# A change to a kernel

A Trainium2 kernel in raw Bass. Each change is traced through the code before it is run; then its result is given, and at the end why.

## The inputs

From the reference program:

~~~python
kernel_name = 'mk_flamingo_gated_d2_seqx_r8_ea58e5'
~~~

The reference program's inputs, by name, type and shape:

~~~text
x: float32 [64, 64, 256]
ctx_2048: float32 [64, 64, 256]
g_xattn: float32 [2]
g_ffn: float32 [2]
L0_xattn_gamma: float32 []
L0_ffn_w1: float32 [1024, 256]
L0_ffn_w2: float32 [256, 1024]
L1_xattn_decay: float32 []
L1_xattn_W_in: float32 [256, 256]
L1_xattn_b_in: float32 [256]
L1_xattn_W_out: float32 [256, 256]
L1_xattn_b_out: float32 [256]
L1_xattn_gamma: float32 [256]
L1_xattn_beta: float32 [256]
L1_ffn_Wg: float32 [8, 256]
L1_ffn_W1: float32 [896, 256]
L1_ffn_W2: float32 [256, 896]
L1_ffn_W3: float32 [896, 256]
L1_ffn_A1: float32 [8, 32, 256]
L1_ffn_B1: float32 [8, 896, 32]
L1_ffn_A2: float32 [8, 32, 896]
L1_ffn_B2: float32 [8, 256, 32]
L1_ffn_A3: float32 [8, 32, 256]
L1_ffn_B3: float32 [8, 896, 32]
~~~

## The kernel

This version passes the check below. Parts that the changes do not touch are left out, as marked.

~~~python
from contextlib import ExitStack
import concourse.bass as bass
from concourse import mybir
ALU = mybir.AluOpType
ACT = mybir.ActivationFunctionType
AX = mybir.AxisListType
BF16 = mybir.dt.bfloat16
F32 = mybir.dt.float32
U32 = mybir.dt.uint32
P = 128
NB, S, D = 64, 64, 256
TILES = NB * S // P
# ... lines 13 to 27 left out
def at_least(eng, sem, value):
    if value > 0:
        eng.wait_ge(sem, value)
# ... lines 31 to 36 left out
def attention(nc, t, ctx):
    with ExitStack():
        sem = t["att"]
        def sb(name, shape, dt=F32):
            return ctx.enter_context(nc.sbuf_tensor(name, shape, dt))
# ... lines 42 to 92 left out
        def sync(sp):
# ... lines 94 to 97 left out
            def load_values(j):
                at_least(sp, sem("v_copied"), 2 * j)
# ... lines 100 to 108 left out
            def load_pack(T):
                u, s = T % 2, T % SLOTS
                sp.wait_ge(sem(f"parts_out{u}"), 32 * (T // 2 + 1))
                at_least(sp, sem("s2_head"), PER_TILE * (T - SLOTS + 1))
# ... lines 113 to 126 left out
            def store_pv(j):
# ... lines 128 to 134 left out
                at_least(sp, sem("inverse"), j - 1)
# ... lines 136 to 145 left out
            def load_ratio(j):
                u = j % 2
                sp.wait_ge(sem(f"pv_out{u}"), 32 * (j // 2 + 1))
                at_least(sp, sem("x_done"), j)
# ... lines 150 to 187 left out
        def gpsimd(pool):
# ... lines 189 to 206 left out
            def rate(T):
                u = T % 2
                pool.wait_ge(sem("mean_var"), T + 1)
                at_least(pool, sem("z"), T - 1)
# ... lines 211 to 222 left out
            def split_maxima(T):
                flat = neg_max[:, T % 2, :, :, :].rearrange("p b h m -> p b (h m)")
                pool.wait_ge(sem("max_done"), HEADS * (T + 1))
                at_least(pool, sem("neg_turned"), T)
                nc.gpsimd.tensor_copy(neg_parts[:, :, 0, :], flat).then_inc(sem("neg_parts"), 1)
                pool.wait_ge(sem("neg_parts"), 2 * T + 1)
                nc.gpsimd.tensor_tensor(neg_parts[:, :, 1, :], flat, neg_parts[:, :, 0, :], ALU.subtract
                                        ).then_inc(sem("neg_parts"), 1)
            def copy_values(T):
# ... lines 232 to 234 left out
                at_least(pool, sem("pv_done"), 4 * (T - 1))
# ... lines 236 to 275 left out
        def scalar(act):
            def normalize(T):
                act.wait_ge(sem("rate"), 3 * T + 3)
                rows_in(act, T)
                at_least(act, sem("parts"), 2 * T)
                nc.scalar.activation(z[:, :], x[:, T, :], ACT.Identity, scale=rstd[:, T % 2, 1:2], bias=rstd[:, T % 2, 2:3]
                                     ).then_inc(sem("z"), 1)
            def copy_maxima(T):
# ... lines 284 to 286 left out
                if T == TOTALS:
                    nc.scalar.copy(t["total"][:, :], s2[:, place_of_maxima[T] % 3, 480:482]).then_inc(prep("total"), 1)
                bank = s2[0:64, place_of_maxima[T] % 3, 0:64].bitcast(BF16)
                nc.scalar.copy(neg_rows[:, T % 2, :], bank).then_inc(sem("neg_rows"), 1)
            def copy_pv(U):
# ... lines 292 to 297 left out
                nc.scalar.copy(pv_sb[:, j % 2, u, T % 2, :], pv[:, u, :]).then_inc(sem("pv_sb"), 1)
# ... lines 299 to 307 left out
            for i in range(HEADS_ALL):
                m, at = divmod(i, PER_TILE)
                act.wait_ge(sem("s2_head"), i + 1)
                if i % 4 == 0:
                    at_least(act, sem("pv_done"), i // 4 - PROBS // 4 + 1)
# ... lines 313 to 324 left out
        def vector(dve):
            def statistics(T):
                rows_in(dve, T)
                at_least(dve, sem("mean_var"), T)
                nc.vector.bn_stats(stat6[:, :], x[:, T, :]).then_inc(sem("stats"), 1)
                dve.wait_ge(sem("stats"), T + 1)
                at_least(dve, sem("rate"), 3 * (T - 1))
# ... lines 332 to 351 left out
            for n in range(HEADS_ALL // 2):
# ... lines 353 to 355 left out
                if p == 0:
                    at_least(dve, sem("neg_parts"), 2 * T - 2)
# ... lines 358 to 367 left out
                    nc.vector.tensor_reduce(t["part"][:, j:j + 1], t["nat"][("w1", "w2")[j]][:, :, :], AX.XY, ALU.add,
                                            apply_absolute_value=True).then_inc(prep("wsum"), 1)
            return invert
        def tensor(pe):
            pe.wait_ge(sem("identb"), 1)
            def step(i):
                j, r = i + LEAD, None
                if j < HEADS_ALL:
# ... lines 376 to 380 left out
                    if b1 == 0:
                        at_least(pe, sem("max_done"), n - 1)
# ... lines 383 to 387 left out
                        pe.wait_ge(sem(f"neg_in{T % 2}"), 32 * (T // 2 + 1))
                    wait_for_place(pe, r)
                for k in range(2):
                    if i >= 0:
                        last = nc.tensor.matmul(s2[:, r % 3, k * D:(k + 1) * D], second[rows2, 1, k * P:(k + 1) * P],
                                                second[rows2, 0, :], start=True, stop=True)
                        if k == 1:
                            last.then_inc(sem("s2_head"), 1)
                    if j < HEADS_ALL:
                        last = nc.tensor.matmul(s1[:, 2 * (n % 2) + b1, k * D:(k + 1) * D],
                                                first[rows1, 0, k * P:(k + 1) * P], first[rows1, 1, :], start=True, stop=True)
                        if b1 == k == 1:
                            last.then_inc(sem("s1_done"), 1)
            def turn_maxima(T):
                pe.wait_ge(sem("neg_parts"), 2 * T + 2)
                wait_for_place(pe, place_of_maxima[T])
                if T == TOTALS:
                    pe.wait_ge(prep("wsum"), 2)
                    for j in range(2):
                        nc.tensor.matmul(s2[:, place_of_maxima[T] % 3, 480 + j:481 + j], t["ones"][:, :], t["part"][:, j:j + 1],
                                         start=True, stop=True)
                nc.tensor.transpose(s2[0:64, place_of_maxima[T] % 3, 0:64].bitcast(BF16),
                                    neg_parts[:, :, :, :].rearrange("p b i c -> p (b i c)"), identb[:, :]
                                    ).then_inc(sem("neg_turned"), 1)
            def values(k, a):
                T, q = divmod(k, 4)
                u, g = divmod(q, 2)
                if a == 0:
                    pe.wait_ge(sem("exp_done"), 4 * k + 4)
                    if q == 0:
                        pe.wait_ge(sem("v_copied"), T + 1)
                    if g == 0:
                        at_least(pe, sem("pv_sb"), 2 * T + u)
                for e in range(2):
                    for b in range(2):
                        h, j = 4 * e + 2 * g + u, 2 * b + e
                        last = nc.tensor.matmul(pv[32 * j:32 * j + 32, u, :], vT[:, T % 2, a, b, h, :],
                                                probs[:, (4 * k + 2 * e + b) % PROBS, a, :],
                                                start=(g == a == 0), stop=(g == a == 1), skip_group_check=True)
                if a == 1:
                    last.then_inc(sem("pv_done"), 1)
            def heads(start, end):
                for i in range(start, end):
                    if i < HEADS_ALL:
                        step(i)
                    if (i + 19) % PER_TILE == 0 and 0 <= (i + 19) // PER_TILE < TILES:
                        turn_maxima((i + 19) // PER_TILE)
                    for g, a, after in ((0, 0, 7), (0, 1, 9), (1, 0, 10), (1, 1, 12)):
                        U, off = divmod(i - after, 8)
                        if off == 0 and 0 <= U < FOURS // 2:
                            values(2 * U + g, a)
            return heads
        return {"sync": sync, "gpsimd": gpsimd, "scalar": scalar, "vector": vector, "tensor": tensor}
CT = 4
CHUNKS = TILES // CT
N = CT * P
# ... lines 444 to 450 stand in the diff
    "a_ps": 4, "a_hi": 4, "a_lo": 4, "a_masked": 8, "f0": 7, "fd": 7, "silu": 14, "gated": 14, "weighted": 14,
    "mixed": 7, "g1_hi": 7, "gc_hi": 7, "g1_lo": 7, "gc_lo": 7, "p_ps": 4, "p_read": 4, "m_hi": 2, "m_lo": 2,
    "dve_main": 2, "down": 4, "out_sb": 4, "stored": 16,
}
def tokens(nc, t, ctx):
    with ExitStack():
        sem, att, prep = t["tok"], t["att"], t["prep"]
        nat = t["nat"]
        def sb(name, shape, dt=F32):
            return ctx.enter_context(nc.sbuf_tensor(name, shape, dt))
        def need(eng, name, c, k):
            at_least(eng, sem(name), c * PER[name] + k)
        xres, identb, ident = t["x"], t["identb"], t["ident"]
        st6 = sb("st6", [P, CT, 6])
        mv = sb("mv", [P, CT, 2])
        sm = sb("sm", [P, 17, CT])
        powers = sb("exponents", [P, 3, CT])
        d4 = sb("d4", [P, CT, D])
        xq = sb("xq", [P, CT, D], BF16)
        xqT = sb("xqT", [P, 2, N], BF16)
# ... lines 471 to 477 stand in the diff
        y4 = d4
        xT_hi, xT_lo, mask, rw_rows = t["xT_hi"], t["xT_lo"], t["mask"], t["rw_rows"]
        logits = sb("logits", [P, CT, E])
        top = sb("top", [P, CT, 8])
        top_i = sb("top_i", [P, CT, 8], U32)
        top_f = sb("top_f", [P, CT, 2])
        experts = sb("experts", [P, CT, E])
        onehot = sb("onehot", [P, CT, E])
        rw = sb("rw", [P, CT, 2])
        rw_rest = sb("rw_rest", [P, CT, 2])
        gpack = sb("gpack", [P, CT, 32], BF16)
        gT = sb("gT", [32, N], BF16)
        sel = sb("sel", [32, 6, P], BF16)
        sel_ones = y2[0:32, 0, :].bitcast(BF16).rearrange("p (a b) -> p a b", b=P)
        taken = [0]
        def main(size):
            taken[0] += size
            return t["main"][:, taken[0] - size:taken[0]]
        def halves(n):
            return main(n * N // 2).bitcast(BF16).rearrange("p (a b) -> p a b", b=N)
        a_hi, a_lo = halves(4), halves(4)
        am = main(4 * 2 * 2 * N // 2).bitcast(BF16).rearrange("p (q s b n) -> p q s b n", q=4, s=2, b=2)
        sil, gated, w0, w1, wc = (main(2 * N).rearrange("p (a b) -> p a b", b=N) for _ in range(5))
        g1_hi, g1_lo, gc_hi, gc_lo = (halves(FT) for _ in range(4))
        pm = [sil[:, 0, :], sil[:, 1, :], gated[:, 0, :]]
        m_hi, m_lo = a_hi, a_lo
        out_sb = wc[:, :, :].rearrange("p a (b d) -> p (a b) d", d=D)
        X, Y = t["bank"][:, 0:4, :], t["bank"][:, 4:8, :]
        Y0b = Y[:, 0, :].bitcast(BF16)
        Y3b = Y[:, 3, :].bitcast(BF16)
        BANKS = (2, 3, 0, 1)
        SCALES = (10, 16)
        ORDER = [(0, 0)] + [o for f in range(1, FT) for o in ((f, 0), (f - 1, 1))] + [(FT - 1, 1)]
        AT = {o: n for n, o in enumerate(ORDER)}
        def xrow(c, j):
            return xres[:, c * CT + j, :]
        def xchunk(c):
            return xres[:, c * CT:(c + 1) * CT, :].rearrange("p a l -> p (a l)")
        def xchunk4(c):
            return xres[:, c * CT:(c + 1) * CT, :]
        def flat(ap):
            return ap.rearrange("p a b -> p (a b)")
        SPLIT = ("W1", "A1", "A3", "W3", "B1", "B3", "B2", "W2", "A2")
        wide, ones, tmp = (t[n] for n in ("wide", "ones", "tmp"))
        kvs, kvsT, uT, bcol, brow = (t[n] for n in ("z", "kvsT", "uT", "bcol", "brow"))
        SUMMARIES = ((t["rest"], 8), (t["summ"], NB))
        KVS, S_OUT = (X[:, 1, 0:D], X[:, 2, 0:D]), (X[:, 1, D:2 * D], X[:, 2, D:2 * D])
        def kvsT_out(k, m):
            return X[:, 0, 128 * k + 64 * m:128 * k + 64 * m + SUMMARIES[k][1]]
        def u_out(k, m):
            return X[:, 0, 256 + 128 * k + 64 * m:256 + 128 * k + 64 * m + SUMMARIES[k][1]]
        def constants(pool):
            consts = sem("consts")
            nc.gpsimd.memset(sel_ones[:, :, :], 1.0).then_inc(consts, 1)
            nc.gpsimd.memset(gpack[:, :, :], 0.0).then_inc(consts, 1)
            nc.gpsimd.iota(top_i[:, :, :], pattern=[[0, CT], [1, E]], base=0, channel_multiplier=0).then_inc(consts, 1)
# ... lines 534 to 553 left out
                count[0] += 1
                ins.then_inc(prep("decay"), 1)
                dve.wait_ge(prep("decay"), count[0])
            V.memset(t["ones"][:, :], 1.0).then_inc(prep("ones"), 1)
            link(V.memset(t["unit"][:, :], 1.0))
            link(V.memset(wide[:, :], 0.0))
            dve.wait_ge(att("expd"), 1)
            link(V.tensor_scalar(tmp[:, 1:2], t["expd"][:, :], 1.0, None, ALU.add))
            link(V.reciprocal(tmp[:, 2:3], tmp[:, 1:2]))
            link(V.tensor_scalar(t["decays"][:, :], t["unit"][:, :], tmp[:, 2:3], None, ALU.mult))
            link(V.tensor_tensor_scan(t["decays"][:, :], t["decays"][:, :], t["unit"][:, :], 0.0, ALU.mult, ALU.add))
            link(V.tensor_reduce(tmp[:, 3:4], t["decays"][:, :], AX.X, ALU.add))
            link(V.tensor_scalar(tmp[:, 4:5], tmp[:, 3:4], 1.0 / S, None, ALU.mult))
            dve.wait_ge(prep("in_last"), 16)
            for b in range(2):
                link(V.tensor_tensor(powers[:, b, :], powers[:, b, :], t["decays"][:, :], ALU.mult))
            link(V.tensor_reduce(tmp[:, 5:7], powers[:, :, :], AX.X, ALU.add))
            V.tensor_scalar(wide[:, 62:64], tmp[:, 5:7], 1.0 / S, None, ALU.mult).then_inc(prep("wide"), 1)
        t["decayed"] = decayed
        heads_of = attention(nc, t, ctx)
        block = ctx.enter_context(nc.Block())
        def run(step):
            for c in range(CHUNKS - 2):
                step(c, c + 1, c + 2)
            step(CHUNKS - 2, CHUNKS - 1, None)
            step(CHUNKS - 1, None, None)
        @block.sync
        def _(sp):
            store_inverse, load_ratio, store_pv = heads_of["sync"](sp)
            def load(n):
                sp.dma_start(nat[n][:, :, :], t[n + "_dram"]).then_inc(prep("in_" + n), 16)
            def store_summaries(k, first, end):
                sp.wait_ge(prep("summ"), k + 1)
                sp.dma_start(t["summ_dram"][first:end], SUMMARIES[k][0][first:end, :].unsqueeze(1).to_broadcast(
                    [end - first, HEADS, D])).then_inc(prep("summ_out"), 16)
            def summaries(e):
                need(sp, "hq", e, CT)
                for j in range(CT):
                    src = t["summ_dram"][(e * CT + j) * 2:(e * CT + j) * 2 + 2, :, :].rearrange("b h l -> (b h) l")
                    sp.dma_start(summ[:, j, :], src.unsqueeze(0).to_broadcast([DH, 2 * HEADS, D])).then_inc(sem("summ_in"), 16)
            LAST = TILES // 2 - 1
            sp.wait_ge(prep("ternary"), 2)
            for n in ("W1", "W3", "A1"):
                load(n)
            store_inverse(LAST - 1)
            load_ratio(LAST - 1)
            sp.wait_ge(att("pv_done"), HEADS_ALL // 4)
            for n in ("A3", "B1", "B3"):
                load(n)
            store_pv(LAST)
            store_summaries(0, 0, 8)
            sp.wait_ge(prep("summ_out"), 16)
            summaries(0)
            sp.wait_ge(prep("kvs"), 2)
            load("W2")
            load("A2")
            store_inverse(LAST)
# ... lines 611 to 618 stand in the diff
                    sp.dma_start(t["out_dram"][:, c * CT:(c + 1) * CT, :], out_sb[:, :, :]).then_inc(sem("stored"), 16)
                else:
                    for j in range(CT):
                        need(sp, "out_sb", c, j + 1)
                        sp.dma_start(t["out_dram"][:, c * CT + j, :], out_sb[:, j, :]).then_inc(sem("stored"), 16)
            run(step)
            sp.wait_ge(sem("stored"), 16 * (CHUNKS - 1 + CT))
        @block.gpsimd
        def _(pool):
            gain, add, copy_values = heads_of["gpsimd"](pool)
            def rstd(c, mv_name, name, k, count="pool_pre", shift=False):
                need(pool, mv_name, c, 1)
                nc.gpsimd.tensor_scalar(sm[:, 1, :], mv[:, :, 1], EPS, 1.0, ALU.add, ALU.mult).then_inc(sem(count), 1)
                if shift:
                    nc.gpsimd.tensor_scalar(sm[:, 2, :], mv[:, :, 0], -1.0, 1.0, ALU.mult, ALU.mult).then_inc(sem(count), 1)
                    k += 1
                need(pool, count, c, k)
                nc.gpsimd.tensor_tensor(sm[:, 0, :], sm[:, 1, :], powers[:, 0, :], ALU.pow
                                        ).then_inc(sem(count if shift else name), 1)
                if shift:
                    need(pool, count, c, k + 1)
                    nc.gpsimd.tensor_tensor(sm[:, 1, :], sm[:, 2, :], sm[:, 0, :], ALU.mult).then_inc(sem(name), 1)
            def weigh(c, o):
                f, slot = ORDER[o]
                need(pool, "gated", c, o + 1)
                if slot == 0:
                    need(pool, "mixed", c, max(f - 1, 0))
                    nc.gpsimd.tensor_tensor(w0[:, f % 2, :], gated[:, o % 2, :], rw_rows[:, 0, :], ALU.mult
                                            ).then_inc(sem("weighted"), 1)
                else:
                    need(pool, "g1_lo", c, max(f - 1, 0))
                    nc.gpsimd.tensor_tensor(w1[:, f % 2, :], gated[:, o % 2, :], rw_rows[:, 1, :], ALU.mult
                                            ).then_inc(sem("weighted"), 1)
                    need(pool, "weighted", c, o + 1)
                    need(pool, "gc_lo", c, max(f - 1, 0))
                    if f == 0:
                        need(pool, "stored", c, 0)
                    nc.gpsimd.tensor_tensor(wc[:, f % 2, :], w0[:, f % 2, :], w1[:, f % 2, :], ALU.add
                                            ).then_inc(sem("mixed"), 1)
            def begin_rate(c):
                need(pool, "mv1", c, 1)
                nc.gpsimd.tensor_tensor(sm[:, 2, :], mv[:, :, 1], powers[:, 1, :], ALU.pow).then_inc(sem("pool_begin"), 1)
                need(pool, "pool_begin", c, 1)
                rstd(c, "mv1", "pow1", 2, "pool_begin")
            def begin_rounded(c):
                need(pool, "q_in", c, 1)
                need(pool, "xqT_ps", c, 0)
                nc.gpsimd.tensor_scalar(flat(xq[:, :, :]), flat(d4[:, :, :]), -ROUND, 1.0, ALU.add, ALU.mult
# ... lines 667 to 673 stand in the diff
                if c is not None:
                    need(pool, "spread", c, 6)
                    if c == 0:
                        add(TILES // 2 - 1)
                    weigh(c, 0)
                for s in range(1, FT):
                    if e is not None and s <= 4:
                        hidden_rounded(e, s - 1)
                    if e is not None and s == 5:
                        need(pool, "ssq", e, 4)
                        nc.gpsimd.tensor_tensor(sm[:, 9, :], sm[:, 8, :], powers[:, 1, :], ALU.pow
                                                ).then_inc(sem("norm2"), 1)
                    if c is not None:
                        weigh(c, 2 * s - 1)
                    if g is not None and s == 4:
                        begin_rate(g)
                    if e is not None and s == FT - 1:
                        rstd(e, "mv2", "rstd2", 1, shift=True)
                    if c is not None:
                        weigh(c, 2 * s)
                    if g is not None and s == 5:
                        begin_rounded(g)
                if c is not None:
                    weigh(c, 2 * FT - 1)
                if e is not None:
                    rstd(e, "mv3", "rstd3", 4)
                    rstd(e, "mv4", "rstd4", 5, shift=True)
                    need(pool, "gap", e, 1)
                    nc.gpsimd.tensor_tensor(sm[:, 12, :], powers[:, 2, :], sm[:, 11, :], ALU.pow).then_inc(sem("exp_gap"), 1)
            LAST = TILES // 2 - 1
            begin_rate(0)
            gain(LAST - 2)
            copy_values(TILES - 1)
            begin_rounded(0)
            begin_rate(1)
            add(LAST - 2)
            begin_rounded(1)
            gain(LAST - 1)
            for j in range(CT):
                hidden_rounded(0, j)
            need(pool, "ssq", 0, 4)
            nc.gpsimd.tensor_tensor(sm[:, 9, :], sm[:, 8, :], powers[:, 1, :], ALU.pow).then_inc(sem("norm2"), 1)
            add(LAST - 1)
            rstd(0, "mv2", "rstd2", 1, shift=True)
            gain(LAST)
            rstd(0, "mv3", "rstd3", 4)
            rstd(0, "mv4", "rstd4", 5, shift=True)
            need(pool, "gap", 0, 1)
            nc.gpsimd.tensor_tensor(sm[:, 12, :], powers[:, 2, :], sm[:, 11, :], ALU.pow).then_inc(sem("exp_gap"), 1)
            run(step)
        @block.scalar
        def _(act):
            copy_pv = heads_of["scalar"](act)
            def silu(c, o):
                f, slot = ORDER[o]
                need(act, "fd" if slot else "f0", c, f + 1)
                need(act, "gated", c, o - 1)
                if o == 0:
                    need(act, "m_lo", c, 0)
                nc.scalar.activation(sil[:, o % 2, :], X[:, 2 * (f % 2), :], ACT.Silu).then_inc(sem("silu"), 1)
            def high(c, f):
                if c == f == 0:
                    act.wait_ge(prep("lo"), len(SPLIT))
                need(act, "weighted", c, AT[f, 1] + 1)
                need(act, "p_ps", c, 0)
                nc.scalar.copy(g1_hi[:, f, :], w1[:, f % 2, :]).then_inc(sem("g1_hi"), 1)
                need(act, "mixed", c, f + 1)
                need(act, "down", c, 0)
                nc.scalar.copy(gc_hi[:, f, :], wc[:, f % 2, :]).then_inc(sem("gc_hi"), 1)
            def a_high(c, q):
                need(act, "a_ps", c, q + 1)
                if q == 0:
                    need(act, "a_masked", c, 0)
                    need(act, "down", c, 0)
                nc.scalar.copy(a_hi[:, q, :], X[:, q, :]).then_inc(sem("a_hi"), 1)
            def spread(c):
                need(act, "m_lo", c, 0)
                need(act, "mixed", c, 0)
                for v in range(6):
                    need(act, "spread_ps", c, v + 1)
                    dst = mask[:, v, :] if v < 4 else rw_rows[:, v - 4, :]
                    nc.scalar.copy(dst, Y[:, 2 + v % 2, :]).then_inc(sem("spread"), 1)
            def x_turned(c):
                need(act, "xqT_ps", c, 1)
                need(act, "hp", c, 0)
                nc.scalar.copy(flat(xqT[:, :, :]), Y0b).then_inc(sem("xqT"), 1)
            def hidden(c, j):
                need(act, "hp", c, j + 1)
                need(act, "hq", c, j - 1)
                if j == 0:
                    need(act, "logits_ps", c, 0)
                    need(act, "x_lo", c, 0)
                if j == 1:
                    need(act, "ys", c, 0)
                need(act, "ssq", c, j)
                nc.scalar.activation(h[:, j % 2, :], flat(Y[:, 1:3, :]), ACT.Gelu, scale=sm[:, SCALES[c % 2], j:j + 1]
                                     ).then_inc(sem("gelu"), 1)
                need(act, "gelu", c, j + 1)
                nc.scalar.activation(junk[:, :], h[:, j % 2, :], ACT.Square, accum_out=sm[:, 8, j:j + 1]
# ... lines 773 to 780 stand in the diff
                need(act, "xq", c, 0)
                for j in range(CT):
                    last = nc.scalar.activation(d4[:, j, :], xrow(c, j), ACT.Identity, scale=1.0, bias=sm[:, 7, j:j + 1])
                last.then_inc(sem("centered"), 1)
            def normed(c, rate, name):
                need(act, rate, c, 1)
                for j in range(CT):
                    last = nc.scalar.activation(y4[:, j, :], xrow(c, j), ACT.Identity, scale=sm[:, 0, j:j + 1],
                                                bias=sm[:, 1, j:j + 1])
                last.then_inc(sem(name), 1)
            def z_turned(c):
                need(act, "zT", c, 1)
                need(act, "hq", c, CT - 1)
                nc.scalar.copy(flat(xTf[:, :, :]), flat(Y[:, 1:3, :])).then_inc(sem("xTf"), 1)
                need(act, "xTf", c, 1)
                nc.scalar.copy(flat(xT_hi[:, :, :]), flat(xTf[:, :, :])).then_inc(sem("x_hi"), 1)
            def split(*names):
                for n in names:
                    if n == "B2":
                        act.wait_ge(prep("early"), 16 * len(t["early"]))
                    else:
                        act.wait_ge(prep("in_" + n), 16)
                    if n == "W2":
                        act.wait_ge(att("x_done"), TILES // 2)
                    nc.scalar.copy(t[n + "_hi"], nat[n][:, :, :]).then_inc(prep("hi"), 1)
            def step(c, e, g):
                if c > 0:
                    for q in range(4):
                        a_high(c, q)
                if e is not None:
                    x_turned(e)
                if c == 0:
                    split("W2", "A2")
                if c is not None:
                    silu(c, 0)
                for s in range(1, FT):
                    if e is not None and s <= 4:
# ... lines 818 to 825 stand in the diff
                            high(c, s - 2)
                    if g is not None and s == 4:
                        center(g)
                if e is not None:
                    need(act, "xq", min(e + 1, CHUNKS - 1), 1)
                    normed(e, "rstd2", "xm")
                if c is not None:
                    silu(c, 2 * FT - 1)
                    high(c, FT - 2)
                    high(c, FT - 1)
                if e is not None:
                    normed(e, "rstd4", "z")
                    z_turned(e)
                    spread(e)
            hidden(0, 0)
            copy_pv(2 * TILES - 1)
            for j in range(1, CT):
                hidden(0, j)
                hidden_turned(0, j - 1)
            hidden_turned(0, CT - 1)
            split("W1", "A1", "A3", "W3", "B1", "B3", "B2")
            need(act, "xq", 1, 1)
            normed(0, "rstd2", "xm")
            normed(0, "rstd4", "z")
            z_turned(0)
            act.wait_ge(prep("lo"), SPLIT.index("W3") + 1)
            for q in range(4):
                a_high(0, q)
            spread(0)
            run(step)
        @block.vector
        def _(dve):
            invert = heads_of["vector"](dve)
            links = {}
            def link(ins, c, name="dve_pre"):
                links[name] = links.get(name, 0) % PER[name] + 1
                ins.then_inc(sem(name), 1)
                need(dve, name, c, links[name])
            def small(dst, c, op, *args, name="dve_pre", **kw):
                link(op(sm[:, dst, :], *args, **kw), c, name)
            def stats(rows, c, name, count="dve_pre"):
                for j in range(CT):
                    last = nc.vector.bn_stats(st6[:, j, :], rows(j))
                link(last, c, count)
                for j in range(CT):
                    last = nc.vector.bn_aggr(mv[:, j, :], st6[:, j, :])
                last.then_inc(sem(name), 1)
                need(dve, name, c, 1)
            def gate(c, o):
                f, slot = ORDER[o]
                need(dve, "silu", c, o + 1)
                need(dve, "weighted", c, o - 1)
                nc.vector.tensor_tensor(gated[:, o % 2, :], sil[:, o % 2, :], X[:, 2 * (f % 2) + 1, :], ALU.mult
                                        ).then_inc(sem("gated"), 1)
            def low(c, f):
                need(dve, "g1_hi", c, f + 1)
                nc.vector.tensor_tensor(g1_lo[:, f, :], w1[:, f % 2, :], g1_hi[:, f, :], ALU.subtract).then_inc(sem("g1_lo"), 1)
# ... lines 883 to 948 left out
            def hidden_scaled(c, j):
                if j == 0:
                    need(dve, "norm2", c, 0)
# ... lines 952 to 956 left out
                V.tensor_scalar(h[:, j % 2, :], h[:, j % 2, :], sm[:, 15, j:j + 1], ROUND, ALU.mult, ALU.add).then_inc(sem("hr"), 1)
            def y_out(c, j):
                need(dve, "y", c, j + 1)
                V.tensor_copy(y2[:, j, :], Y[:, 0, 0:D]).then_inc(sem("y2"), 1)
            def first_factors(c):
                need(dve, "norm2", c, 1)
# ... lines 963 to 968 left out
            def add_first(c):
                need(dve, "y2", c, 4)
                for j in range(CT):
                    last = V.scalar_tensor_tensor(out=xrow(c, j), in0=y2[:, j, :], scalar=sm[:, 4, j:j + 1],
                                                  in1=xrow(c, j), op0=ALU.mult, op1=ALU.add)
                link(last, c)
            def plus_beta(c):
                V.tensor_tensor(y2[:, :, :], xchunk4(c), t["beta"][:, :].unsqueeze(1).to_broadcast([P, CT, D]), ALU.add
                                ).then_inc(sem("xb"), 1)
            def plus_summary(c):
                need(dve, "xm", c, 1)
                need(dve, "summ_in", c, 16 * CT)
                V.tensor_tensor(flat(y4[:, :, :]), flat(y4[:, :, :]), flat(summ[:, :, :]), ALU.add).then_inc(sem("ys"), 1)
                need(dve, "ys", c, 1)
            def add_block(c):
# ... lines 984 to 989 left out
                for j in range(CT):
                    last = V.scalar_tensor_tensor(out=xrow(c, j), in0=y4[:, j, :], scalar=sm[:, 0, j:j + 1],
                                                  in1=y2[:, j, :], op0=ALU.mult, op1=ALU.add)
# ... lines 993 to 995 left out
            def x_low(c):
                need(dve, "x_hi", c, 1)
                V.tensor_tensor(flat(xT_lo[:, :, :]), flat(xTf[:, :, :]), flat(xT_hi[:, :, :]), ALU.subtract
                                ).then_inc(sem("x_lo"), 1)
            def top_two(c):
                need(dve, "logits_ps", c, 1)
                V.tensor_copy(flat(logits[:, :, :]), Y[:, 0, 0:CT * E]).then_inc(sem("logits"), 1)
# ... lines 1003 to 1048 left out
            def x_turned(c):
                need(dve, "xqT_ps", c, 1)
                V.tensor_copy(flat(xqT[:, :, :]), Y0b).then_inc(sem("xqT"), 1)
# ... lines 1052 to 1083 left out
            ternary(1, "w2", t["mean2"], t["w2T"])
# ... lines 1085 to 1108 left out
            stats(lambda j: xrow(0, j), 0, "mv2")
# ... lines 1110 to 1127 left out
            def step(c, e, g):
# ... lines 1129 to 1134 left out
                for s in range(1, FT):
# ... lines 1136 to 1149 left out
                    if e is not None and s == FT - 1:
                        stats(lambda j: xrow(e, j), e, "mv2")
# ... lines 1152 to 1185 left out
        def _(pe):
            heads = heads_of["tensor"](pe)
            mm = nc.tensor.matmul
            PARTS = ((0, 0), (1, 0), (0, 1))
            def products(out, pairs, start, stop):
                n = len(pairs) * 3
                for i, (lhs, rhs) in enumerate(pairs):
                    for k, (a, b) in enumerate(PARTS):
                        last = mm(out, lhs[a], rhs[b], start=start and i == k == 0, stop=stop and 3 * i + k == n - 1,
# ... lines 1195 to 1223 left out
                for w in range(2):
                    need(pe, ("silu", "gated")[w], c, AT[f, 0] + 1)
                    for k in range(2):
                        last = lora(w, k, f, 1, X[:, 2 * (f % 2) + w, :], k == 1)
                last.then_inc(sem("fd"), 1)
            def down(c, j):
                need(pe, "p_read", c, j + 1)
                js = slice(j * P, (j + 1) * P)
                products(X[:, BANKS[j], 0:D], [((gc_hi[:, f, js], gc_lo[:, f, js]),
                                                (t["W2_hi"][:, f, :], t["W2_lo"][:, f, :])) for f in range(FT)],
                         True, False)
            def down_lora(c, j):
                need(pe, "m_lo", c, 2)
                js = slice(j * P, (j + 1) * P)
                products(X[:, BANKS[j], 0:D], [((m_hi[:, k, js], m_lo[:, k, js]),
                                                (t["B2_hi"][:, k, :], t["B2_lo"][:, k, :])) for k in range(2)],
                         False, True).then_inc(sem("down"), 1)
            def a_products(c, qs=range(4)):
                need(pe, "x_lo", c, 1)
                need(pe, "x_hi", c, 1)
                for q in qs:
                    need(pe, "out_sb", c, -1 if q == 0 else 0)
                    wt, es = ("A1", "A3")[q // 2], slice(q % 2 * P, (q % 2 + 1) * P)
                    products(X[:, q, :], [((t[wt + "_hi"][:, k, es], t[wt + "_lo"][:, k, es]),
                                           (xT_hi[:, k, :], xT_lo[:, k, :])) for k in range(2)], True, True
                             ).then_inc(sem("a_ps"), 1)
            def back(c, q, fs):
                if q < 2:
                    need(pe, "gated", c, AT[FT - 2, 1] + 1)
                else:
                    need(pe, "gated", c, 2 * FT)
                es = slice(q // 2 * P, (q // 2 + 1) * P)
                hi, lo = (g1_hi, g1_lo) if q % 2 else (gc_hi, gc_lo)
                for f in fs:
                    if q < 2:
                        need(pe, "g1_lo" if q % 2 else "gc_lo", c, f + 1)
                    last = products(X[:, BANKS[q], :], [((t["A2_hi"][:, f, es], t["A2_lo"][:, f, es]),
                                                         (hi[:, f, :], lo[:, f, :]))], f == 0, f == FT - 1)
                if f == FT - 1:
                    last.then_inc(sem("p_ps"), 1)
            def up(c, j):
                if j == 0:
                    need(pe, "xqT", c, 1)
                    need(pe, "xTf", c, 0)
                    need(pe, "spread", c, 0)
                need(pe, "gelu", c, j)
                for n in range(2):
                    for k in range(2):
                        last = mm(Y[:, 1 + n, :], xqT[:, k, j * P:(j + 1) * P], t["w1T"][:, k, n * 512:(n + 1) * 512],
                                  start=(k == 0), stop=(k == 1))
                last.then_inc(sem("hp"), 1)
            def turn_hidden(c, j):
                need(pe, "hq", c, j + 1)
                need(pe, "hqT", c, j)
                if j == 0:
                    need(pe, "spread", c, 0)
                for n in range(8):
# ... lines 1281 to 1290 stand in the diff
                need(pe, "gT", c, 0)
                for k in range(2):
                    for j in range(CT):
                        last = nc.tensor.transpose(Y0b[:, (k * CT + j) * P:(k * CT + j + 1) * P],
                                                   xq[:, j, k * P:(k + 1) * P], identb[:, :])
                last.then_inc(sem("xqT_ps"), 1)
            def turn_z(c):
                need(pe, "z", c, 1)
                need(pe, "gelu", c, 4)
                for k in range(2):
                    for j in range(CT):
                        last = nc.tensor.transpose(Y[:, 1 + k, j * P:(j + 1) * P], y4[:, j, k * P:(k + 1) * P], ident[:, :])
                last.then_inc(sem("zT"), 1)
            def route(c):
                need(pe, "xTf", c, 1)
                need(pe, "y2", c, 4)
                for j in range(CT):
                    for k in range(2):
                        last = mm(Y[:, 0, j * E:(j + 1) * E], xTf[:, k, j * P:(j + 1) * P], t["WgT"][:, k, :],
                                  start=(k == 0), stop=(k == 1), skip_group_check=True)
                last.then_inc(sem("logits_ps"), 1)
            def turn_routing(c):
                need(pe, "routing", c, 1)
                need(pe, "logits", c, 1)
                for j in range(CT):
                    last = nc.tensor.transpose(Y0b[0:32, j * P:(j + 1) * P], gpack[:, j, :], identb[:, :])
# ... lines 1317 to 1323 stand in the diff
                        need(pe, "spread", c, v - 1)
                    mm(Y[:, 2 + v % 2, :], sel[:, v, :], gT[:, :], start=True, stop=True).then_inc(sem("spread_ps"), 1)
            def step(c, e, g):
                if c > 0:
                    a_products(c)
                if e is not None:
                    turn_xq(e)
                if c is not None:
                    first(c, 0)
                if e is not None:
                    up(e, 0)
# ... lines 1335 to 1342 stand in the diff
                        up(e, s)
                    if e is not None and 2 <= s <= 5:
                        second_product(e, s - 2)
                if c is not None:
                    second(c, FT - 1)
                    if c == 0:
                        pe.wait_ge(prep("lo"), len(SPLIT))
                    for fs in (range(FT - 2), (FT - 2,), (FT - 1,)):
                        for q in range(3):
                            back(c, q, fs)
                    back(c, 3, range(FT))
                down(c, 0)
                if e is not None:
                    turn_z(e)
                down(c, 1)
                if e is not None:
                    route(e)
                    down(c, 2)
                    down(c, 3)
                    turn_routing(e)
                else:
                    down_lora(c, 0)
                    down(c, 2)
                    down_lora(c, 1)
                    down(c, 3)
                    down_lora(c, 2)
                    down_lora(c, 3)
                if e is not None:
                    for k in range(3):
                        down_lora(c, k)
                        spread(e, (2 * k, 2 * k + 1))
                    down_lora(c, 3)
            def position_sums(k, tiles):
                n = SUMMARIES[k][1]
                for i in tiles:
                    last = mm(KVS[k][0:n, :], wide[:, 62 - 2 * i:62 + n - 2 * i], t["ctx"][:, i, :],
                              start=(i == 4 * k), stop=(i == (3, TILES - 1)[k]), skip_group_check=True)
                if i == (3, TILES - 1)[k]:
                    last.then_inc(prep("kvs"), 1)
            def sums_turned(k):
                n = SUMMARIES[k][1]
                pe.wait_ge(prep("kvs_sb"), k + 1)
                for m in range(2):
                    last = nc.tensor.transpose(kvsT_out(k, m), kvs[0:n, m * P:(m + 1) * P], ident[0:n, 0:n])
                last.then_inc(prep("kvsT"), 1)
            def sums_in(k):
                n = SUMMARIES[k][1]
                pe.wait_ge(prep("kvsT_sb"), k + 1)
                pe.wait_ge(prep("in_linear"), 32)
                for m in range(2):
                    for i in range(2):
                        last = mm(u_out(k, m), t["Win"][:, i, m * P:(m + 1) * P], kvsT[:, i, 0:n], start=(i == 0),
                                  stop=(i == 1), skip_group_check=True)
                last.then_inc(prep("u"), 1)
            def sums_out(k):
                n = SUMMARIES[k][1]
                pe.wait_ge(prep("u_sb"), k + 1)
                for i in range(2):
                    mm(S_OUT[k][0:n, :], uT[:, i, 0:n], t["Wout"][:, i, :], start=(i == 0), stop=False, skip_group_check=True)
                mm(S_OUT[k][0:n, :], ones[0:1, 0:n], brow[:, :], start=False, stop=True, skip_group_check=True
# ... lines 1403 to 1415 left out
            turn_hidden(0, 0)
# ... lines 1417 to 1420 left out
            turn_hidden(0, 1)
            up(0, 3)
            second_product(0, 1)
            turn_hidden(0, 2)
            sums_out(0)
            second_product(0, 2)
            turn_hidden(0, 3)
# ... lines 1428 to 1444 left out
def program(nc, a, out):
    with ExitStack() as ctx:
        def sb(name, shape, dt=F32):
            return ctx.enter_context(nc.sbuf_tensor(name, shape, dt))
# ... lines 1449 to 1452 left out
        t["bank"] = ctx.enter_context(nc.psum_tensor("bank", [P, 8, 512], F32))
# ... lines 1454 to 1456 left out
        shapes = [{"ternary_hi": ("w1T", (2, F1)), "ternary_lo": ("w2T", (F1 // P, D))}.get(n, (n, dims)) for n, dims in shapes]
# ... lines 1458 to 1529 left out
    last = _np.zeros((P, 2, S), _np.float32)
# ... lines 1531 to 1567 left out
~~~

## The check

Each version is built for the chip and then run in the instruction-level simulator with its race detector on. The run must end, and the outputs must be finite and agree with the reference within bounds. A version can fail by a data race, a semaphore race, a deadlock, NaN or inf, wrong values, a read of memory that it has not written, or a refusal by the build. The simulator fills memory that was never written with NaN and refuses most reads of bytes that still belong to an earlier tile.

## Change 1, to the kernel above

~~~diff
--- before.py
+++ after.py
@@ -444,7 +444,7 @@
 TINY = EPS * 1e-12 / 32.0
 PER = {
     "dve_pre": 35, "dve_begin": 12, "neg_mean": 1, "centered": 1, "mv1": 1, "pow1": 1, "q_in": 1, "xq": 1, "xqT_ps": 1, "xqT": 1, "hp": 4, "gelu": 4, "ssq": 4,
-    "absmax": 4, "hr": 4, "hq": 4, "hqT_ps": 4, "hqT": 4, "y": 4, "y2": 4, "norm2": 1, "pool_pre": 7, "pool_begin": 2, "mv2": 1,
+    "absmax": 4, "hr": 4, "hq": 4, "hqT_ps": 4, "hqT": 4, "hq_turned0": 8 * CT, "hq_turned1": 8 * CT, "y": 4, "y2": 4, "norm2": 1, "pool_pre": 7, "pool_begin": 2, "mv2": 1,
     "rstd2": 1, "xm": 1, "ys": 1, "mv3": 1, "rstd3": 1, "xb": 1, "x3": 1, "mv4": 1, "rstd4": 1, "z": 1,
     "zT": 1, "xTf": 1, "x_hi": 1, "x_lo": 1, "logits_ps": 1, "logits": 1, "gap": 1, "exp_gap": 1, "routing": 1,
     "gT_ps": 1, "gT": 1, "spread_ps": 6, "spread": 6, "summ_in": 16 * CT,
@@ -471,7 +471,7 @@
         h = sb("h", [P, 2, F1])
         junk = sb("junk", [P, F1], BF16)
         hq = sb("hq", [P, 2, F1], BF16)
-        hqT = sb("hqT", [P, 8, P], BF16)
+        hqT = sb("hqT", [P, 2, 8, P], BF16)
         y2 = sb("y2", [P, CT, D])
         xTf = h[:, 0, :].rearrange("p (a b) -> p a b", b=N)
         summ = h[:, 1, :].rearrange("p (a b) -> p a b", b=D)
@@ -611,8 +611,14 @@
             load_ratio(LAST)
             store_summaries(1, 8, NB)
             sp.wait_ge(prep("summ_out"), 32)
+            def hidden_turned(e):
+                for j in range(CT):
+                    need(sp, "hq", e, j + 1)
+                    need(sp, "y", e, j - 1)
+                    sp.dma_start(hqT[:, j % 2, :, :], hq[:, j % 2, :], transpose=True).then_inc(sem(f"hq_turned{j % 2}"), 16)
             def step(c, e, g):
                 if e is not None:
+                    hidden_turned(e)
                     summaries(e)
                 if e is not None:
                     need(sp, "out_sb", c, CT)
@@ -667,7 +673,10 @@
                                         ).then_inc(sem("xq"), 1)
             def hidden_rounded(c, j):
                 need(pool, "hr", c, j + 1)
-                need(pool, "hqT_ps", c, j - 1)
+                if c == 0 or (c == 1 and j < 2):
+                    at_least(pool, sem("hqT_ps"), min(c * CT + j - 1, CT))
+                if c > 0:
+                    need(pool, f"hq_turned{j % 2}", c - 1, 16 * (j // 2))
                 nc.gpsimd.tensor_scalar(hq[:, j % 2, :], h[:, j % 2, :], -ROUND, 1.0, ALU.add, ALU.mult
                                         ).then_inc(sem("hq"), 1)
             def step(c, e, g):
@@ -773,8 +782,8 @@
                                      ).then_inc(sem("ssq"), 1)
             def hidden_turned(c, j):
                 need(act, "hqT_ps", c, j + 1)
-                need(act, "y", c, j)
-                nc.scalar.copy(flat(hqT[:, :, :]), Y3b).then_inc(sem("hqT"), 1)
+                need(act, "y", c, j - 1)
+                nc.scalar.copy(flat(hqT[:, j % 2, :, :]), Y3b).then_inc(sem("hqT"), 1)
             def center(c):
                 need(act, "neg_mean", c, 1)
                 need(act, "zT", c, -1)
@@ -818,8 +827,6 @@
                         hidden(e, s - 1)
                     if c is not None:
                         silu(c, 2 * s - 1)
-                    if e is not None and 2 <= s <= 5:
-                        hidden_turned(e, s - 2)
                     if c is not None:
                         silu(c, 2 * s)
                         if s >= 2:
@@ -1281,10 +1288,13 @@
                     last = nc.tensor.transpose(Y3b[:, n * P:(n + 1) * P], hq[:, j % 2, n * P:(n + 1) * P], identb[:, :])
                 last.then_inc(sem("hqT_ps"), 1)
             def second_product(c, j):
-                need(pe, "hqT", c, j + 1)
+                if c == 0:
+                    need(pe, "hqT", c, j + 1)
+                else:
+                    need(pe, f"hq_turned{j % 2}", c - 1, 16 * (j // 2 + 1))
                 need(pe, "xqT" if j == 0 else "y2", c, max(j, 1))
                 for n in range(8):
-                    last = mm(Y[:, 0, 0:D], hqT[:, n, :], t["w2T"][:, n, :], start=(n == 0), stop=(n == 7))
+                    last = mm(Y[:, 0, 0:D], hqT[:, j % 2, n, :], t["w2T"][:, n, :], start=(n == 0), stop=(n == 7))
                 last.then_inc(sem("y"), 1)
             def turn_xq(c):
                 need(pe, "xq", c, 1)
@@ -1317,7 +1327,8 @@
                 last.then_inc(sem("gT_ps"), 1)
             def spread(c, vs):
                 need(pe, "gT", c, 1)
-                need(pe, "hqT", c, 4)
+                if c == 0:
+                    need(pe, "hqT", c, 4)
                 need(pe, "xTf", c, 1)
                 for v in vs:
                     if v >= 2:
@@ -1335,8 +1346,6 @@
                 for s in range(1, FT):
                     if c is not None:
                         first(c, s)
-                    if e is not None and 2 <= s <= 5:
-                        turn_hidden(e, s - 2)
                     if c is not None:
                         second(c, s - 1)
                     if e is not None and s <= 3:
~~~

### Trace

1. The diff in order.
- `PER`: adds `hq_turned0` and `hq_turned1`, 8*CT = 32 each per chunk.
- `hqT`: [P, 8, P] becomes [P, 2, 8, P] bf16, 2048 more bytes per partition.
- sync: new `hidden_turned(e)`, four transposing DMAs from `hq[:, j % 2, :]` into `hqT[:, j % 2, :, :]`, placed before `summaries(e)`.
- gpsimd `hidden_rounded`: the `hqT_ps` wait is limited to early trips; a `hq_turned` wait is added for c > 0.
- scalar `hidden_turned`: slot j % 2, `y` wait one lower; its call in `step` is removed.
- tensor `second_product`: waits `hqT` for c = 0, otherwise `hq_turned`; reads slot j % 2.
- tensor `spread`: `hqT` wait only for c = 0. `turn_hidden` is removed from `step`.

2. Counts. TILES = 32, CT = 4, so CHUNKS = 8. Each slot gets two DMAs of 16 per chunk, 32, which equals `PER`. DMAs start with e = 1, and every `need` uses c - 1, so chunk 1 has base 0. Chunk 1: j = 0 and 1 need 16, j = 2 and 3 need 32. Chunk 4: base 96, then 112 and 128. Chunk 7: base 192, then 208 and 224. The counts agree.

3. Is the DMA legal? It is issued on SP, the destination is SBUF, the dtype is bf16, and the source has 128 partitions. The Trainium skill's DMA page allows the plain transpose only from SP or ACT, with 2-byte data, a partition dim in multiples of 16 and 32-byte alignment; the slots are 2048 bytes apart. The source is [128, 1024], the destination [128, 8, 128], with element count equal. The old path put `hq[:, j % 2, n * P:(n + 1) * P]` transposed into block n, so the natural reading, `hqT[p, n, c] = hq[c, 128n + p]`, reproduces it. How the builder maps a three-dim destination is not printed, so a small risk remains. The same page warns that transposes of two streams corrupt each other; the only transposing DMAs printed are those on SP.

4. Is `hq` written before each DMA, and kept until it is read? `need(sp, "hq", e, j + 1)` for e = 1, j = 0 is `hq` >= 5, the increment of `hidden_rounded(1, 0)`. Overwrites:
- c = 1, j = 0: `min(4 - 1, 4)` = 3 transposes, so PE has read (0, 2), the last user of slot 0.
- c = 1, j = 1: 4, so (0, 3) is read.
- c = 1, j = 2: `hq_turned0` >= 16, the DMA of (1, 0). j = 3: `hq_turned1` >= 16.
- c = 2, j = 0: `hq_turned0` >= 32, the DMA of (1, 2). j = 1: `hq_turned1` >= 32.
- c = 7, j = 3: `hq_turned1` >= 192 + 16, the DMA of (7, 1).
From c = 1, j = 2 on, each overwrite waits for the full count of the DMA that read the slot.

5. Is `hqT` free before each write? On chunk 0, ACT copies (0, 2) into slot 0 after `y` >= 1, meaning `second_product(0, 0)` ended; (0, 3) needs 2. On chunk 1, SP waits `y` >= 4 + j - 1: for j = 0, 3, after product (0, 2); for j = 1, 4, after (0, 3); for j = 2, 5, after (1, 0); for j = 3, 6, after (1, 1). ACT's last copies into the slots also precede these products, since PE waited on `hqT`. Every slot is covered.

6. Can one semaphore be met by two DMAs in flight? The DMA page warns that sharing needs care. (1, 2) follows (1, 0) on `hq_turned0`. It is issued only after `hq` >= 7, and `hidden_rounded(1, 2)` waited for 16, so (1, 0) has landed. It also waits `y` >= 5, so PE has passed its own wait of 16. For (2, 0), `hq` >= 9 stands behind `hq_turned0` >= 32, and `y` >= 7 shows PE passed its wait of 32. Slot 1 runs likewise one count later. No increment can reach a wait meant for another.

7. Is there a cycle in step(0, 1, 2)? Pool does `hidden_rounded(1, 0)` and (1, 1) at s = 1 and 2 with the old counts. SP issues DMA 0 and 1 on `y` 3 and 4, both from chunk 0. At s = 3 and 4 Pool waits for those two DMAs only. PE at s = 2 runs `up(1, 2)` and then `second_product(1, 0)`, waiting for DMA 0, which needs nothing later on PE. SP's j = 2 needs `y` 5, produced there; j = 3 needs `y` 6, from s = 3. ACT's `hidden(1, 3)` at s = 4 needs `hq` >= 6, already available after Pool's s = 2. No cycle.

8. Can SP be held by the previous step? SP's step(1, 2, 3) starts after `need(sp, "out_sb", 0, CT)`. PE's `a_products(1)` also waits `out_sb`: 3 for q = 0, 4 for the rest, and precedes `second_product(2, 0)`. So output of chunk 0 does not depend on a later product on PE. DVE's exact place for `out_sb` is left out, but that gate already stands ahead of PE's new wait. `summaries(e)` now follows `y` 4e + 2, which PE reaches at s = 3, before `plus_summary` needs it. In the final step e is None and no transpose is issued.

9. What did the removed PE and ACT blocks protect? Bank Y3 was written by `turn_hidden` and read by ACT. On chunks above 0 only the printed `spread` uses it. `turn_hidden` waited `spread` c * 6 at j = 0; `up(e, 0)` still has `need(pe, "spread", c, 0)`, so ACT's copies from banks Y2 and Y3 are complete before PE writes them again. On chunk 0, `spread` keeps `need(pe, "hqT", c, 4)`, so Y3b is read before it is overwritten.

10. Were other orders carried by these waits? PE's writes of Y1 and Y2 in `up` wait on `gelu`; `turn_z` waits `z` and `gelu` 4. `second_product` keeps `xqT` or `y2` for bank Y0. ACT's writes into `h` wait on `hq`, `logits_ps`, `x_lo` and `ys`; `z_turned` waits `hq` 3, and `summaries` waits `hq` 4 before filling `h[:, 1]`. `x_turned` waits `hp`. None needs the dropped `hqT_ps` or `y` wait.

11. Does anyone still wait for `hqT` or `hqT_ps` beyond 4? The printed users are `turn_hidden` and ACT's `hidden_turned`, both now only (0, j), the chunk-0 branches, and `hidden_rounded`, capped by `min(..., CT)`. The left-out DVE lines do not show any such wait, and DVE has no printed use of that bank. Space: 2048 extra bytes per partition; the total cannot be formed from the printed allocations.

12. Weighing. No fault follows from the printed lines. The riskiest new access is the DMA write into `hqT`, closed on one side by `need(sp, "y", e, j - 1)` and on the other by the `hq_turned` wait in `second_product`. The remaining risks are the builder's reading of the three-dim transpose destination and the unseen space total. The forecast is a pass.

Verdict before the run: it passes the check (chance of passing: 75 in 100).

### Result

The version passed the check. It also gave the right result on a Trainium2 chip.

## Why change 1 passed

A near version failed with a semaphore race:

~~~text
SemaphoreRace: PE (I-14085) waits for semaphore $154 tok_hq_turned >= 1, which can be met part-way through SP (I-782) (incremented it to 16): on hardware the wait may pass before all of it has landed.
~~~

From that version to this one:

~~~diff
--- before.py
+++ after.py
@@ -445,5 +445,5 @@
 PER = {
     "dve_pre": 35, "dve_begin": 12, "neg_mean": 1, "centered": 1, "mv1": 1, "pow1": 1, "q_in": 1, "xq": 1, "xqT_ps": 1, "xqT": 1, "hp": 4, "gelu": 4, "ssq": 4,
-    "absmax": 4, "hr": 4, "hq": 4, "hqT_ps": 4, "hqT": 4, "hq_turned": 16 * CT, "y": 4, "y2": 4, "norm2": 1, "pool_pre": 7, "pool_begin": 2, "mv2": 1,
+    "absmax": 4, "hr": 4, "hq": 4, "hqT_ps": 4, "hqT": 4, "hq_turned0": 8 * CT, "hq_turned1": 8 * CT, "y": 4, "y2": 4, "norm2": 1, "pool_pre": 7, "pool_begin": 2, "mv2": 1,
     "rstd2": 1, "xm": 1, "ys": 1, "mv3": 1, "rstd3": 1, "xb": 1, "x3": 1, "mv4": 1, "rstd4": 1, "z": 1,
     "zT": 1, "xTf": 1, "x_hi": 1, "x_lo": 1, "logits_ps": 1, "logits": 1, "gap": 1, "exp_gap": 1, "routing": 1,
@@ -616,5 +616,5 @@
                     need(sp, "hq", e, j + 1)
                     need(sp, "y", e, j - 1)
-                    sp.dma_start(hqT[:, j % 2, :, :], hq[:, j % 2, :], transpose=True).then_inc(sem("hq_turned"), 16)
+                    sp.dma_start(hqT[:, j % 2, :, :], hq[:, j % 2, :], transpose=True).then_inc(sem(f"hq_turned{j % 2}"), 16)
             def step(c, e, g):
                 if e is not None:
@@ -677,5 +677,5 @@
                     at_least(pool, sem("hqT_ps"), min(c * CT + j - 1, CT))
                 if c > 0:
-                    at_least(pool, sem("hq_turned"), 16 * ((c - 1) * CT + j - 1))
+                    need(pool, f"hq_turned{j % 2}", c - 1, 16 * (j // 2))
                 nc.gpsimd.tensor_scalar(hq[:, j % 2, :], h[:, j % 2, :], -ROUND, 1.0, ALU.add, ALU.mult
                                         ).then_inc(sem("hq"), 1)
@@ -1292,5 +1292,5 @@
                     need(pe, "hqT", c, j + 1)
                 else:
-                    need(pe, "hq_turned", c - 1, j + 1)
+                    need(pe, f"hq_turned{j % 2}", c - 1, 16 * (j // 2 + 1))
                 need(pe, "xqT" if j == 0 else "y2", c, max(j, 1))
                 for n in range(8):
~~~

The easiest place to break is PE's read of `hqT[:, j % 2, n, :]`, now filled by a DMA. The line that keeps it right is `need(pe, f"hq_turned{j % 2}", c - 1, 16 * (j // 2 + 1))`: chunk 1 asks for 16, 16, 32, 32, each the full count of the DMA that fills that slot.

The near version had `need(pe, "hq_turned", c - 1, j + 1)` against increments of 16. For c = 1, j = 0 that is a wait for 1, the message's `tok_hq_turned >= 1`, which one SP DMA meets part-way. The rule stands in the message and in the Trainium skill's DMA page: only the full 16 per DMA means that all data landed.

The near version also kept one semaphore for both slots. DMAs j and j + 1 can be in flight together, since SP waits only on `hq` and `y`, so even multiples of 16 could be filled by the later DMA; that variant was not run. With one semaphore per slot, the next DMA on the same semaphore waits for `hq` j + 3, which Pool raises only after the earlier DMA's full count, and for `y` of the slot's previous product, which PE finishes only after its own wait.

The trace in hindsight. The forecast was right. Step 6 decided it, with the counts of step 2: two DMAs of one semaphore are never in flight together, and every wait is a full count.

Step 5's order stands too: chunk 0's products waited on `hqT`, so ACT's last copies precede them and the `y` counts that SP waits for. 

The pass settles, for the simulator and for the chip run, the open doubts of steps 3 and 11: the three-dim transpose destination and the space total. Steps 8 and 11 rested partly on left-out DVE lines.

To carry over. When a DMA replaces an engine's copy, check that each wait on it asks for the full 16 per DMA, and that a further DMA on the same semaphore, which the wait does not count, is issued only behind the landing of the counted ones or behind that wait.
